# A change to a kernel

A Trainium2 kernel in raw Bass. Each change is traced through the code before it is run; then its result is given, and at the end why.

## The inputs

From the reference program:

~~~python
kernel_name = 'mk_early_fusion_d1_tok_img1024_r4_dc9029'
~~~

The reference program's inputs, by name, type and shape:

~~~text
x: float32 [32, 3, 96, 96]
txt: float32 [32, 77, 256]
L0_tok_Wp: float32 [768, 256]
L0_tok_bp: float32 [256]
L0_tok_ln1_g: float32 [768]
L0_tok_ln1_b: float32 [768]
L0_tok_ln2_g: float32 [256]
L0_tok_ln2_b: float32 [256]
L0_attn_Wq: float32 [256, 256]
L0_attn_Wk: float32 [256, 256]
L0_attn_Wv: float32 [256, 256]
L0_attn_Wproj: float32 [256, 256]
L0_attn_lq1: float32 [16]
L0_attn_lk1: float32 [16]
L0_attn_lq2: float32 [16]
L0_attn_lk2: float32 [16]
L0_ffn_w_gate: float32 [704, 256]
L0_ffn_w_up: float32 [704, 256]
L0_ffn_w_down: float32 [256, 704]
~~~

## The kernel

This version passes the check below. Parts that the changes do not touch are left out, as marked.

~~~python
import math
from contextlib import ExitStack
from functools import partial
import concourse.bass as bass
import numpy as np
from concourse import mybir
F32 = mybir.dt.float32
F32R = mybir.dt.float32r
I32 = mybir.dt.int32
ALU = mybir.AluOpType
ACT = mybir.ActivationFunctionType
AXX = mybir.AxisListType.X
P = 128
NSEQ, C_IN, HW, PATCH = 32, 3, 96, 16
SIDE = HW // PATCH
NIMG = SIDE * SIDE
NTXT = 77
T = NIMG + NTXT
D = 256
KD = D // P
PD = PATCH * PATCH * C_IN
KP = PD // P
NPATCH = NSEQ * NIMG
PT = NPATCH // P
ROWS = NSEQ * T
FT = (ROWS + P - 1) // P
LAST = ROWS - (FT - 1) * P
HX = D + 2
NH = 8
SH = 2 * NH
HD = D // SH
VD = D // NH
GS = 4
NG = SH // GS
CH = P // HD
INTER = 704
KI = (INTER + P - 1) // P
HALF = INTER // 2
# ... lines 39 to 41 left out
LN_EPS = 1e-5
RMS_EPS = float(np.finfo(np.float32).eps)
# ... lines 44 to 48 left out
def after(engine, sem, value):
    if not (isinstance(value, int) and value <= 0):
        engine.wait_ge(sem, value)
def blocks(ap, n):
    return ap.rearrange("p (b e) -> p b e", e=n)
def spread(ap, n):
    return ap.unsqueeze(2).broadcast_to([ap.shape[0], ap.shape[1], n])
def pass_wait(engine, passed):
    engine.sem_inc(passed, 1)
def newton(dve, root_made, step, i, v, r, a, b, rs):
    dve.wait_ge(root_made, i + 1)
    dve.tensor_tensor(a, r, r, ALU.mult).then_inc(step, 1)
    dve.wait_ge(step, 3 * i + 1)
    dve.scalar_tensor_tensor(b, a, -0.5, v, ALU.mult, ALU.mult).then_inc(step, 1)
    dve.wait_ge(step, 3 * i + 2)
    dve.scalar_tensor_tensor(rs, b, 1.5, r, ALU.add, ALU.mult).then_inc(step, 1)
    dve.wait_ge(step, 3 * i + 3)
def early_fusion(nc, patches, txt, wp, bp, g1, b1, g2, b2, wqkv_t, wproj_t, lambdas, wgu, wdown,
                 cos_sin, out):
    h_dram = nc.dram_tensor("h_dram", (NPATCH, D), F32).ap()
    h2_dram = nc.dram_tensor("h2_dram", (FT * P, HX), F32).ap()
    with ExitStack() as ctx:
        def local(stack, name, shape, dt=F32):
            return stack.enter_context(nc.sbuf_tensor(name, shape, dt))
        sb = partial(local, ctx)
        def sem(name):
            return ctx.enter_context(nc.semaphore(name))
        dve_passed, pool_passed = sem("dve_passed"), sem("pool_passed")
        bank4 = ctx.enter_context(nc.psum_tensor("bank4", [P, 4, 512], F32))
        bank2 = ctx.enter_context(nc.psum_tensor("bank2", [P, 2, 512], F32))
        bank_a = ctx.enter_context(nc.psum_tensor("bank_a", [P, 512], F32))
        bank_b = ctx.enter_context(nc.psum_tensor("bank_b", [P, 512], F32))
        ident = sb("ident", [P, P])
        head_rows = sb("head_rows", [P, CH])
        wqkv_hi, wqkv_lo = sb("wqkv_hi", [P, KD, 3 * D], F32R), sb("wqkv_lo", [P, KD, 3 * D], F32R)
        wproj_hi, wproj_lo = sb("wproj_hi", [P, KD, D], F32R), sb("wproj_lo", [P, KD, D], F32R)
# ... lines 85 to 87 left out
        lam = sb("lam", [P, 1])
        def split3(pe, dst, a_hi, a_lo, w_hi, w_lo, chunks):
            passes = [(a, w, k) for k in range(chunks) for a, w in ((a_hi, w_hi), (a_hi, w_lo), (a_lo, w_hi))]
            for n, (a, w, k) in enumerate(passes):
                last = pe.matmul(dst, a(k), w(k), start=(n == 0), stop=(n == len(passes) - 1))
            return last
        part = ExitStack()
        sb = partial(local, part)
# ... lines 96 to 146 left out
        with nc.Block() as block:
# ... lines 148 to 278 left out
            def _(act):
                act.preload_act_table_set("natural_log_exp_and_others")
                def root(v, log, r, s_v, s_log, s_r, i):
                    act.wait_ge(s_v, i + 1)
                    act.activation(log, v, ACT.Ln).then_inc(s_log, 1)
                    act.wait_ge(s_log, i + 1)
                    act.activation(r, log, ACT.Exp, scale=-0.5).then_inc(s_r, 1)
# ... lines 286 to 303 left out
                act.activation(wproj_hi[:], wproj_raw[:], ACT.Copy).then_inc(s_whi, 1)
                act.wait_ge(s_q, 5)
                act.activation(wf[:], wn, ACT.Copy, scale=CODE).then_inc(s_q_act, 1)
                for n, (srcs, dsts) in enumerate(wgroups):
                    act.wait_ge(s_wtr, n + 1)
                    for hi, lo, at, width, rows in dsts:
                        i = act.activation(hi, weight_ps[n % 2][0:rows, at:at + width], ACT.Copy)
                    i.then_inc(s_wev, 1)
            @block.gpsimd
            def _(pool):
                pool.memset(ident[:], 0.0).then_inc(s_ident, 1)
                pool.memset(head_rows[:], 1.0).then_inc(s_ident, 1)
                pool.wait_ge(s_ident, 2)
                pool.affine_select(out=ident[:], in_=ident[:], compare_op=ALU.not_equal, fill=1.0, base=0,
                                   pattern=[[-1, P]], channel_multiplier=1).then_inc(s_ident, 1)
                pool.affine_select(out=head_rows[:], in_=head_rows[:], compare_op=ALU.is_ge, fill=0.0, base=0,
                                   pattern=[[-HD, CH]], channel_multiplier=1).then_inc(s_ident, 1)
                pool.wait_ge(s_ident, 4)
                pool.affine_select(out=head_rows[:], in_=head_rows[:], compare_op=ALU.is_ge, fill=0.0, base=HD - 1,
                                   pattern=[[HD, CH]], channel_multiplier=-1).then_inc(s_ident, 1)
                pool.wait_ge(s_small, 16 * 10)
                def gain(i):
                    after(pool, s_y4, i)
                    pool.wait_ge(s_y2, i + 1)
                    pool.tensor_tensor(y3[:], y2[:], gb2[:, 0, :], ALU.mult).then_inc(s_y3, 1)
                    pool.wait_ge(s_y3, i + 1)
                    after(pool, s_tst, 16 * i)
                    pool.tensor_tensor(y4[:], y3[:], gb2[:, 1, :], ALU.add).then_inc(s_y4, 1)
                gain(0)
                with pool.Fori(1, PT) as i:
                    gain(i)
            @block.tensor
            def _(pe):
                pe.wait_ge(s_wp, 16)
                pe.wait_ge(s_fold, 1)
                for k in range(KP):
                    mm = pe.matmul(bias_ps, b1_wide[:, k, :], wp_sb[:, k, :], start=(k == 0), stop=(k == KP - 1))
                mm.then_inc(s_bias_mm, 1)
                pe.wait_ge(s_ident, 5)
                pe.wait_ge(s_fold, 2)
                def patch_transposes(i):
                    pe.wait_ge(s_pn, i + 1)
                    after(pe, s_pev, i)
                    for k in range(KP):
                        at = k % (KP // 2) * P
                        mm = pe.transpose(bank2[:, k // (KP // 2), at:at + P], pn[:, k * P:(k + 1) * P], ident[:])
                    mm.then_inc(s_ptr, 1)
                def project(i):
                    pe.wait_ge(s_pev, i + 1)
                    after(pe, s_y1, i)
                    for k in range(KP):
                        mm = pe.matmul(tok_ps, p_t[:, k, :], wp_sb[:, k, :], start=(k == 0), stop=(k == KP - 1))
                    mm.then_inc(s_tok, 1)
                patch_transposes(0)
                project(0)
                patch_transposes(1)
                with pe.Fori(1, PT - 1) as i:
                    project(i)
                    patch_transposes(i + 1)
                project(PT - 1)
                pe.wait_ge(s_q, 9)
                pe.wait_ge(s_pad0, 3)
                for n, (srcs, dsts) in enumerate(wgroups):
                    after(pe, s_wlo, 2 + n - 1)
                    for m, (at, w) in enumerate(srcs):
                        mm = pe.transpose(weight_ps[n % 2][:, m * P:(m + 1) * P], wn_pad[:, at:at + P], ident[:])
                    mm.then_inc(s_wtr, 1)
        part.close()
        part = ExitStack()
        sb = partial(local, part)
# ... lines 374 to 466 stand in the diff
                              q_blk[:, c, at:at + GS, :].rearrange("p s t -> p (s t)"),
# ... lines 468 to 474 stand in the diff
                        mm = pe.matmul(pv_ps[s % 2][0:T, s // 2, :], pt[0:T, s, :], v_sb[0:T, s // 2, :],
# ... lines 476 to 530 stand in the diff
                    after(act, m["pv_made"], NG * (b - 1) + g + 1)
# ... lines 532 to 588 stand in the diff
                        table = sn[:, half, :].unsqueeze(1).broadcast_to([T, 2 * SH, HD // 2])
                        pool.tensor_tensor(dst[:, :, half, :], src[:, :, 1 - half, :], table,
                                           ALU.mult).then_inc(m["qk_sin"], 1)
                def mask(b, g):
                    pool.wait_ge(m["exp_made"], NG * b + g + 1)
                    pass_wait(pool, pool_passed)
# ... lines 595 to 722 stand in the diff
        sb = partial(local, part)
        xb, rb = sb("xb", [P, HX]), sb("rb", [P, D])
        xa, x_quot, x_exp, x_small, x_sum, x_code, x_deq = (sb(f"fx_{i}", [P, D]) for i in range(7))
        x_amax, x_short, x_scale, x_inv = (sb(f"fxb_{i}", [P, NB_X]) for i in range(4))
        fx_hi, fx_lo = sb("fx_hi", [P, KD, P], F32R), sb("fx_lo", [P, KD, P], F32R)
        gate, hid, h_quot, h_exp, h_small, h_sum, h_code = (sb(f"fh_{i}", [P, INTER]) for i in range(7))
        h_deq = sb("h_deq", [P, KI * P])
        h_amax, h_short, h_scale, h_inv = (sb(f"fhb_{i}", [P, NB_H]) for i in range(4))
        fh_hi, fh_lo = sb("fh_hi", [P, KI, P], F32R), sb("fh_lo", [P, KI, P], F32R)
        res = sb("res", [P, D])
        gate_ps = bank4[:, 0:2, 0:HALF]
        up_ps = bank4[:, 2:4, 0:HALF]
        down_ps = bank_a[:, 0:D]
        fxt_ps = bank_b[:, 0:KD * P]
        names = ("x_loaded r_loaded stored x_normed x_scales x_quot x_exp x_small x_sum x_coded x_deq xt_made "
                 "xt_high xt_low gate_made up_made silu_made hidden_made h_scales h_quot h_exp h_small h_sum h_coded "
                 "h_deq ht_made ht_high ht_low down_made out_made pad_zeroed")
        f = {n: sem("f_" + n) for n in names.split()}
        def ffn_pipeline(engine, steps):
            steps(-1)
            steps(0)
            with engine.Fori(1, FT - 1) as t:
                steps(t)
            steps(FT - 1)
            steps(FT)
        with nc.Block() as block:
            @block.sync
            def _(sp):
                def load(t):
                    after(sp, f["x_normed"], t)
                    sp.dma_start(xb[:], h2_dram[bass.ds(t * P, P), :]).then_inc(f["x_loaded"], 16)
                def load_residual(t):
                    after(sp, f["out_made"], t)
                    sp.dma_start(rb[:], h2_dram[bass.ds(t * P, P), 0:D]).then_inc(f["r_loaded"], 16)
                def store(t, rows):
                    sp.wait_ge(f["out_made"], t + 1)
                    sp.dma_start(out[bass.ds(t * P, rows), :], res[0:rows, :]).then_inc(f["stored"], 16)
                load(0)
                load(1)
                load_residual(0)
                load(2)
                with sp.Fori(3, FT) as t:
                    load(t)
                    store(t - 3, P)
                    load_residual(t - 2)
                for t in range(FT - 3, FT):
                    store(t, P if t < FT - 1 else LAST)
                    if t < FT - 1:
                        load_residual(t + 1)
                sp.wait_ge(f["stored"], 16 * FT)
            @block.vector
            def _(dve):
                dve.memset(h_deq[:, INTER:KI * P], 0.0).then_inc(f["pad_zeroed"], 1)
                def scales(i, src, amax, short, scale, inv, made, used):
                    dve.tensor_reduce(amax[:], blocks(src[:], BLK), AXX, ALU.max,
                                      apply_absolute_value=True).then_inc(f[made], 1)
                    dve.wait_ge(f[made], 4 * i + 1)
                    dve.tensor_scalar(short[:], amax[:], SHORT / 6.0, MIN_SCALE, ALU.mult, ALU.max).then_inc(f[made], 1)
                    after(dve, f[used], i)
                    dve.tensor_scalar(scale[:], amax[:], -1.0 / (6.0 * CODE), -MIN_SCALE / CODE,
                                      ALU.mult, ALU.min).then_inc(f[made], 1)
                    dve.wait_ge(f[made], 4 * i + 2)
                    dve.reciprocal(inv[:], short[:]).then_inc(f[made], 1)
                def codes(i, quot, exp, small, total, code, s_quot, s_exp, s_small, s_sum, s_coded, used):
# ... lines 787 to 791 left out
                    dve.scalar_tensor_tensor(total[:], exp[:], 1.5, small[:], ALU.max, ALU.add).then_inc(f[s_sum], 1)
# ... lines 793 to 824 left out
                def x_low(t):
                    dve.wait_ge(f["xt_high"], t + 1)
                    dve.tensor_tensor(fx_lo[:].rearrange("p k n -> p (k n)"), fxt_ps,
                                      fx_hi[:].bitcast(F32).rearrange("p k n -> p (k n)"), ALU.subtract).then_inc(f["xt_low"], 1)
                def steps(t):
                    if has(t, -1, FT - 2):
                        x_norm(t + 1)
                    if has(t, 0, FT - 1):
                        hidden(t)
                    if has(t, 1, FT):
                        h_low(t - 1)
                    if has(t, 0, FT - 1):
                        codes(t, h_quot, h_exp, h_small, h_sum, h_code, "h_quot", "h_exp", "h_small", "h_sum", "h_coded", "h_deq")
                    if has(t, 1, FT):
                        add_residual(t - 1)
                    if has(t, -1, FT - 2):
                        x_low(t + 1)
                ffn_pipeline(dve, steps)
            @block.gpsimd
            def _(pool):
# ... lines 845 to 859 left out
                def steps(t):
                    if has(t, -1, FT - 2):
                        x_dequantise(t + 1)
                    if has(t, 0, FT - 1):
                        h_quotient(t)
                        h_dequantise(t)
                ffn_pipeline(pool, steps)
            @block.scalar
            def _(act):
# ... lines 869 to 886 left out
                def x_high(t):
                    act.wait_ge(f["xt_made"], t + 1)
                    after(act, f["up_made"], t)
                    act.activation(fx_hi[:].rearrange("p k n -> p (k n)"), fxt_ps, ACT.Copy).then_inc(f["xt_high"], 1)
                def steps(t):
                    if has(t, -1, FT - 2):
                        x_shrink(t + 1)
                    if has(t, 0, FT - 1):
                        silu(t)
                    if has(t, 1, FT):
                        h_high(t - 1)
                    if has(t, 0, FT - 1):
                        h_shrink(t)
                    if has(t, -1, FT - 2):
                        x_high(t + 1)
                ffn_pipeline(act, steps)
            @block.tensor
            def _(pe):
                def gate_up(t):
                    pe.wait_ge(f["xt_low"], t + 1)
                    after(pe, f["silu_made"], t)
                    hi, lo = (lambda k: fx_hi[:, k, :]), (lambda k: fx_lo[:, k, :])
                    for n in range(4):
# ... lines 910 to 912 left out
                        mm = split3(pe, bank4[:, n, 0:HALF], hi, lo, lambda k: wgu_hi[:, k, cols],
# ... lines 914 to 917 left out
                def h_transposes(t):
                    pe.wait_ge(f["h_deq"], t + 1)
                    after(pe, f["ht_low"], t)
                    for k in range(KI):
                        mm = pe.transpose(bank2[:, k // 4, k % 4 * P:(k % 4 + 1) * P], h_deq[:, k * P:(k + 1) * P], ident[:])
# ... lines 923 to 928 left out
                def x_transposes(t):
                    pe.wait_ge(f["x_deq"], t + 1)
                    after(pe, f["xt_low"], t)
                    for k in range(KD):
                        mm = pe.transpose(fxt_ps[:, k * P:(k + 1) * P], x_deq[:, k * P:(k + 1) * P], ident[:])
                    mm.then_inc(f["xt_made"], 1)
                def steps(t):
                    if has(t, 0, FT - 1):
                        gate_up(t)
                    if has(t, 1, FT):
                        h_transposes(t - 1)
                        down(t - 1)
                    if has(t, -1, FT - 2):
                        x_transposes(t + 1)
# ... lines 943 to 976 left out
~~~

## The check

Each version is built for the chip and then run in the instruction-level simulator with its race detector on. The run must end, and the outputs must be finite and agree with the reference within bounds. A version can fail by a data race, a semaphore race, a deadlock, NaN or inf, wrong values, a read of memory that it has not written, or a refusal by the build. The simulator fills memory that was never written with NaN and refuses most reads of bytes that still belong to an earlier tile.

## Change 1, to the kernel above

~~~diff
--- before.py
+++ after.py
@@ -374,93 +374,97 @@
         hx = sb("hx", [P, D])
         hr = sb("hr", [P, D])
         xn = sb("xn", [P, D])
-        xt_hi, xt_lo = sb("xt_hi", [P, KD, T], F32R), sb("xt_lo", [P, KD, T], F32R)
+        xo_hi, xo_lo = sb("xo_hi", [P, 2 * KD, T], F32R), sb("xo_lo", [P, 2 * KD, T], F32R)
         sq = sb("sq", [P, 2 * D])
-        ssq, vq, rq, nqa, nqb, rsq = (sb(f"qk_{i}", [P, 2 * SH]) for i in range(6))
+        ssq = sb("ssq", [P, 2 * SH])
+        NV = 2 + NH + 2 * SH
+        var, root, root_a, root_b, rstd = (sb(f"var_{i}", [P, NV]) for i in range(5))
+        HEADS, QK = slice(2, 2 + NH), slice(2 + NH, NV)
+        moments = sb("moments", [P, 2, 2])
+        st_in, st_out = sb("st_in", [P, 6]), sb("st_out", [P, 6])
         qkn, qkc, qks, qkr = (sb(f"rope_{i}", [P, 2 * D]) for i in range(4))
         k_t = sb("k_t", [P, KD, T])
         q_blk = sb("q_blk", [P, KD, CH, T])
+        v_next = sb("v_next", [P, D])
         v_sb = sb("v_sb", [P, NH, VD + 1])
         pt = sb("pt", [P, SH, T])
-        s0, rs_1, ratio, eps0 = (sb(f"sum_{i}", [P, NH]) for i in range(4))
+        s0, rs_1, ratio, eps0, ssz = (sb(f"sum_{i}", [P, NH]) for i in range(5))
         w1, z, z2, o = (sb(f"mix_{i}", [P, D]) for i in range(4))
-        ssz, vz, rz, nza, nzb, rsz = (sb(f"hn_{i}", [P, NH]) for i in range(6))
-        ot_hi, ot_lo = sb("ot_hi", [P, KD, T], F32R), sb("ot_lo", [P, KD, T], F32R)
         h2 = sb("h2", [P, HX])
-        st3, ag3, v3, r3, n3a, n3b, rs3 = (sb(f"t3_{i}", [P, n]) for i, n in enumerate((6, 2, 1, 1, 1, 1, 1)))
-        st4, ag4, v4, r4, n4a, n4b = (sb(f"t4_{i}", [P, n]) for i, n in enumerate((6, 2, 1, 1, 1, 1)))
-        mix_ps = bank_a
+        xo_ps = bank_a[:, 0:4 * T].rearrange("p (c t) -> p c t", c=4)
+        proj_ps = bank_a[0:T, 0:D]
         qkt_ps = bank_b[:, 0:4 * T].rearrange("p (c t) -> p c t", c=4)
         qk_ps = bank4[:, 0, :]
         v_ps = bank4[:, 1, 0:D]
         sc_ps = [bank4[:, 2 + i, 0:GS * T] for i in range(2)]
         pv_ps = [bank2[:, i, 0:NH * (VD + 1)].rearrange("p (h d) -> p h d", h=NH) for i in range(2)]
-        names = ("hx_loaded hr_loaded h2_stored ln_stats ln_var ln_log ln_root ln_newton ln_applied "
-                 "xt_made xt_high xt_low qk_made v_made qk_squared qk_sums qk_var qk_log qk_root qk_newton "
-                 "qk_scaled qk_cos qk_sin qk_roped qkt_made kt_copied q_blocked v_copied scores_made "
-                 "exp_made masked pv_made mix_step z_sums z_squared z_var z_log z_root z_newton o_made ot_made "
-                 "ot_high ot_low proj_made h2_added out_stats out_var out_log out_root out_newton h2_ready ones_set")
+        names = ("hx_loaded hr_loaded h2_stored ln_stats out_stats variances root_log root_made newton ln_applied "
+                 "xo_made xo_high xo_low qk_made v_made qk_squared qk_sums qk_var "
+                 "qk_scaled qk_cos qk_sin qk_roped qkt_made kt_copied q_blocked v_staged v_moved scores_made "
+                 "exp_made masked pv_made mix_step z_sums z_squared z_var o_made proj_made h2_added h2_ready ones_set")
         m = {n: sem("a_" + n) for n in names.split()}
+        FIRST, LAST_STEP = -3, NSEQ + 2
         def pipeline(engine, steps):
-            steps(-1)
-            steps(0)
-            steps(1)
-            with engine.Fori(2, NSEQ - 2) as b:
+            for b in range(FIRST, 4):
                 steps(b)
-            steps(NSEQ - 2)
-            steps(NSEQ - 1)
-            steps(NSEQ)
+            with engine.Fori(4, NSEQ - 3) as b:
+                steps(b)
+            for b in range(NSEQ - 3, LAST_STEP + 1):
+                steps(b)
+        def has_roots(b):
+            return has(b, FIRST + 1, LAST_STEP)
         def has(b, lo, hi):
             return not isinstance(b, int) or lo <= b <= hi
+        def seq(b, n):
+            return has(b, -n, NSEQ - 1 - n)
+        def xo_chunks(b):
+            return slice(0 if seq(b, 2) else KD, 2 * KD if seq(b, -2) else KD)
         with nc.Block() as block:
             @block.sync
             def _(sp):
-                def load_x(b):
-                    after(sp, m["ln_applied"], b)
-                    sp.dma_start(hx[0:NIMG, :], h_dram[bass.ds(b * NIMG, NIMG), :]).then_inc(m["hx_loaded"], 16)
-                    sp.dma_start(hx[NIMG:T, :], txt[bass.ds(b * NTXT, NTXT), :]).then_inc(m["hx_loaded"], 16)
-                def load_residual(b):
-                    after(sp, m["h2_added"], b)
-                    sp.dma_start(hr[0:NIMG, :], h_dram[bass.ds(b * NIMG, NIMG), :]).then_inc(m["hr_loaded"], 16)
-                    sp.dma_start(hr[NIMG:T, :], txt[bass.ds(b * NTXT, NTXT), :]).then_inc(m["hr_loaded"], 16)
-                def store(b):
-                    sp.wait_ge(m["h2_ready"], b + 1)
-                    sp.dma_start(h2_dram[bass.ds(b * T, T - 1), :], h2[0:T - 1, :]).then_inc(m["h2_stored"], 16)
-                    sp.dma_start(h2_dram[bass.ds(b * T + T - 1, 1), :], h2[T - 1:T, :]).then_inc(m["h2_stored"], 16)
-                load_x(0)
-                load_x(1)
-                load_residual(0)
-                load_x(2)
-                with sp.Fori(3, NSEQ) as b:
-                    load_x(b)
-                    store(b - 3)
-                    load_residual(b - 2)
-                for b in range(NSEQ - 3, NSEQ):
-                    store(b)
-                    if b < NSEQ - 1:
-                        load_residual(b + 1)
+                def load_rows(dst, b, loaded):
+                    sp.dma_start(dst[0:NIMG, :], h_dram[bass.ds(b * NIMG, NIMG), :]).then_inc(loaded, 16)
+                    sp.dma_start(dst[NIMG:T, :], txt[bass.ds(b * NTXT, NTXT), :]).then_inc(loaded, 16)
+                def steps(b):
+                    if seq(b, -3):
+                        sp.wait_ge(m["h2_ready"], b - 2)
+                        sp.dma_start(h2_dram[bass.ds((b - 3) * T, T - 1), :], h2[0:T - 1, :]).then_inc(m["h2_stored"], 16)
+                        sp.dma_start(h2_dram[bass.ds((b - 3) * T + T - 1, 1), :], h2[T - 1:T, :]).then_inc(m["h2_stored"], 16)
+                    if seq(b, 3):
+                        after(sp, m["ln_applied"], b + 3)
+                        load_rows(hx, b + 3, m["hx_loaded"])
+                    if seq(b, -1):
+                        after(sp, m["h2_added"], b - 1)
+                        load_rows(hr, b - 1, m["hr_loaded"])
+                pipeline(sp, steps)
                 sp.wait_ge(m["h2_stored"], 32 * NSEQ)
             @block.tensor
             def _(pe):
-                def qkv(b):
-                    pe.wait_ge(m["ln_applied"], b + 1)
+                def transposes(b):
                     after(pe, m["h2_added"], b - 2)
-                    for k in range(KD):
-                        mm = pe.transpose(mix_ps[:, k * T:(k + 1) * T], xn[0:T, k * P:(k + 1) * P], ident[0:T, 0:T])
-                    mm.then_inc(m["xt_made"], 1)
-                    pe.wait_ge(m["xt_low"], b + 1)
-                    pe.wait_ge(m["xt_high"], b + 1)
-                    after(pe, m["qk_scaled"], b)
-                    hi, lo = (lambda k: xt_hi[:, k, :]), (lambda k: xt_lo[:, k, :])
-                    split3(pe, qk_ps[0:T, :], hi, lo, lambda k: wqkv_hi[:, k, 0:2 * D],
+                    if seq(b, 2):
+                        pe.wait_ge(m["ln_applied"], b + 3)
+                        for k in range(KD):
+                            mm = pe.transpose(xo_ps[:, k, :], xn[0:T, k * P:(k + 1) * P], ident[0:T, 0:T])
+                    if seq(b, -2):
+                        pe.wait_ge(m["o_made"], b - 1)
+                        for k in range(KD):
+                            mm = pe.transpose(xo_ps[:, KD + k, :], o[0:T, k * P:(k + 1) * P], ident[0:T, 0:T])
+                    mm.then_inc(m["xo_made"], 1)
+                x_hi, x_lo = (lambda k: xo_hi[:, k, :]), (lambda k: xo_lo[:, k, :])
+                o_hi, o_lo = (lambda k: xo_hi[:, KD + k, :]), (lambda k: xo_lo[:, KD + k, :])
+                def qk(b):
+                    pe.wait_ge(m["xo_low"], b + 3)
+                    after(pe, m["qk_scaled"], b + 2)
+                    split3(pe, qk_ps[0:T, :], x_hi, x_lo, lambda k: wqkv_hi[:, k, 0:2 * D],
                            lambda k: wqkv_lo[:, k, 0:2 * D], KD).then_inc(m["qk_made"], 1)
-                    after(pe, m["v_copied"], b)
-                    split3(pe, v_ps[0:T, :], hi, lo, lambda k: wqkv_hi[:, k, 2 * D:3 * D],
+                def v(b):
+                    after(pe, m["v_staged"], b + 2)
+                    split3(pe, v_ps[0:T, :], x_hi, x_lo, lambda k: wqkv_hi[:, k, 2 * D:3 * D],
                            lambda k: wqkv_lo[:, k, 2 * D:3 * D], KD).then_inc(m["v_made"], 1)
                 def scores(b, g):
                     if g == 0:
-                        pe.wait_ge(m["q_blocked"], 2 * b + 2)
-                        pe.wait_ge(m["kt_copied"], b + 1)
+                        pe.wait_ge(m["q_blocked"], b + 1)
                     after(pe, m["exp_made"], NG * b + g - 1)
                     c, at = g // 2, g % 2 * GS
                     pe.matmul(sc_ps[g % 2][0:T, :], k_t[:, c, :],
@@ -468,7 +472,7 @@
                               start=True, stop=True).then_inc(m["scores_made"], 1)
                 def pv(b, g):
                     if g == 0:
-                        pe.wait_ge(m["v_copied"], b + 1)
+                        pe.wait_ge(m["v_moved"], b + 1)
                         after(pe, m["mix_step"], 5 * b)
                     pe.wait_ge(m["masked"], NG * b + g + 1)
                     for s in range(GS * g, GS * (g + 1)):
@@ -476,55 +480,61 @@
                                        start=True, stop=True, skip_group_check=True)
                     mm.then_inc(m["pv_made"], 1)
                 def project(b):
-                    pe.wait_ge(m["o_made"], b + 1)
-                    for k in range(KD):
-                        mm = pe.transpose(mix_ps[:, k * T:(k + 1) * T], o[0:T, k * P:(k + 1) * P], ident[0:T, 0:T])
-                    mm.then_inc(m["ot_made"], 1)
-                    pe.wait_ge(m["ot_low"], b + 1)
-                    split3(pe, mix_ps[0:T, 0:D], lambda k: ot_hi[:, k, :], lambda k: ot_lo[:, k, :],
-                           lambda k: wproj_hi[:, k, :], lambda k: wproj_lo[:, k, :], KD).then_inc(m["proj_made"], 1)
+                    pe.wait_ge(m["xo_low"], b + 3)
+                    split3(pe, proj_ps, o_hi, o_lo, lambda k: wproj_hi[:, k, :],
+                           lambda k: wproj_lo[:, k, :], KD).then_inc(m["proj_made"], 1)
                 def qk_transposes(b):
-                    pe.wait_ge(m["qk_roped"], b + 1)
-                    after(pe, m["q_blocked"], 2 * b)
+                    pe.wait_ge(m["qk_roped"], b + 2)
+                    after(pe, m["q_blocked"], b + 1)
                     for c in range(4):
                         mm = pe.transpose(qkt_ps[:, c, :], qkr[0:T, c * P:(c + 1) * P], ident[0:T, 0:T])
                     mm.then_inc(m["qkt_made"], 1)
                 def steps(b):
-                    if has(b, -1, NSEQ - 2):
-                        qkv(b + 1)
-                    if has(b, 0, NSEQ - 1):
+                    if seq(b, 2) or seq(b, -2):
+                        transposes(b)
+                    if seq(b, 0):
                         scores(b, 0)
                         scores(b, 1)
+                    if seq(b, 2):
+                        qk(b)
+                    if seq(b, 0):
+                        scores(b, 2)
+                        scores(b, 3)
+                    if seq(b, -2):
+                        project(b)
+                    if seq(b, 0):
                         pv(b, 0)
-                    if has(b, 1, NSEQ):
-                        project(b - 1)
-                    if has(b, 0, NSEQ - 1):
-                        scores(b, 2)
                         pv(b, 1)
-                        scores(b, 3)
+                    if seq(b, 1):
+                        qk_transposes(b)
+                    if seq(b, 2):
+                        v(b)
+                    if seq(b, 0):
                         pv(b, 2)
                         pv(b, 3)
-                    if has(b, -1, NSEQ - 2):
-                        qk_transposes(b + 1)
                 pipeline(pe, steps)
             @block.scalar
             def _(act):
                 act.preload_act_table_set("natural_log_exp_and_others")
-                def root(v, r, var, log, made, b):
-                    act.wait_ge(m[var], b + 1)
-                    act.activation(r, v, ACT.Ln).then_inc(m[log], 1)
-                    act.wait_ge(m[log], b + 1)
-                    act.activation(r, r, ACT.Exp, scale=-0.5).then_inc(m[made], 1)
-                def ln_root(b):
-                    root(v3[0:T], r3[0:T], "ln_var", "ln_log", "ln_root", b)
-                def x_high(b):
-                    act.wait_ge(m["xt_made"], b + 1)
-                    after(act, m["v_made"], b)
-                    act.activation(xt_hi[:].rearrange("p k t -> p (k t)"), mix_ps[:, 0:KD * T],
-                                   ACT.Copy).then_inc(m["xt_high"], 1)
+                def roots(b):
+                    if True:
+                        act.wait_ge(m["variances"], b + 3)
+                    if seq(b, 1):
+                        act.wait_ge(m["qk_var"], b + 2)
+                    if seq(b, -2):
+                        act.wait_ge(m["z_var"], b - 1)
+                    act.activation(root[0:T], var[0:T], ACT.Ln).then_inc(m["root_log"], 1)
+                    act.wait_ge(m["root_log"], b + 3)
+                    act.activation(root[0:T], root[0:T], ACT.Exp, scale=-0.5).then_inc(m["root_made"], 1)
+                def xo_high(b):
+                    act.wait_ge(m["xo_made"], b + 3)
+                    after(act, m["v_made"], b + 2)
+                    after(act, m["proj_made"], b - 2)
+                    c = xo_chunks(b)
+                    act.activation(xo_hi[:, c, :], xo_ps[:, c, :], ACT.Copy).then_inc(m["xo_high"], 1)
                 def squares(b):
-                    act.wait_ge(m["qk_made"], b + 1)
-                    after(act, m["qk_sums"], b)
+                    act.wait_ge(m["qk_made"], b + 3)
+                    after(act, m["qk_sums"], b + 2)
                     act.activation(sq[0:T, :], qk_ps[0:T, :], ACT.Square).then_inc(m["qk_squared"], 1)
                 def exps(b, g):
                     act.wait_ge(m["scores_made"], NG * b + g + 1)
@@ -532,57 +542,51 @@
                     act.activation(pt[0:T, GS * g:GS * (g + 1), :].rearrange("p s t -> p (s t)"),
                                    sc_ps[g % 2][0:T, :], ACT.Exp, scale=1.0 / math.sqrt(HD)).then_inc(m["exp_made"], 1)
                 def k_copy(b):
-                    act.wait_ge(m["qkt_made"], b + 1)
-                    after(act, m["scores_made"], NG * b)
+                    act.wait_ge(m["qkt_made"], b + 2)
+                    after(act, m["scores_made"], NG * (b + 1))
                     act.activation(k_t[:], qkt_ps[:, 2:4, :], ACT.Copy).then_inc(m["kt_copied"], 1)
-                def v_copy(b):
-                    act.wait_ge(m["v_made"], b + 1)
-                    after(act, m["pv_made"], NG * b)
-                    if isinstance(b, int) and b == 0:
-                        act.wait_ge(m["ones_set"], 1)
-                    act.activation(v_sb[0:T, :, 0:VD], v_ps[0:T, :].rearrange("p (h d) -> p h d", h=NH),
-                                   ACT.Copy).then_inc(m["v_copied"], 1)
+                def q_blocks(b):
+                    for s in range(CH):
+                        i = act.activation(q_blk[:, :, s, :], qkt_ps[:, 0:KD, :], ACT.Copy, scale=head_rows[:, s:s + 1])
+                    i.then_inc(m["q_blocked"], 1)
+                def v_stage(b):
+                    act.wait_ge(m["v_made"], b + 2)
+                    after(act, m["v_moved"], b + 1)
+                    act.activation(v_next[0:T, :], v_ps[0:T, :], ACT.Copy).then_inc(m["v_staged"], 1)
                 def z_square(b):
-                    act.wait_ge(m["mix_step"], 5 * b + 5)
+                    act.wait_ge(m["mix_step"], 5 * b)
                     act.activation(z2[0:T, :], z[0:T, :], ACT.Square).then_inc(m["z_squared"], 1)
-                def o_high(b):
-                    act.wait_ge(m["ot_made"], b + 1)
-                    after(act, m["proj_made"], b)
-                    act.activation(ot_hi[:].rearrange("p k t -> p (k t)"), mix_ps[:, 0:KD * T],
-                                   ACT.Copy).then_inc(m["ot_high"], 1)
                 def steps(b):
-                    if has(b, -1, NSEQ - 2):
-                        x_high(b + 1)
-                    if has(b, 1, NSEQ):
-                        z_square(b - 1)
-                        root(vz[0:T], rz[0:T], "z_var", "z_log", "z_root", b - 1)
-                    if has(b, -1, NSEQ - 2):
-                        squares(b + 1)
-                    if has(b, 0, NSEQ - 1):
+                    if has_roots(b):
+                        roots(b)
+                    if seq(b, 2) or seq(b, -2):
+                        xo_high(b)
+                    if seq(b, 1):
+                        v_stage(b)
+                    if seq(b, 0):
                         exps(b, 0)
                         exps(b, 1)
-                    if has(b, -1, NSEQ - 2):
-                        root(vq[0:T], rq[0:T], "qk_var", "qk_log", "qk_root", b + 1)
-                    if has(b, 1, NSEQ):
-                        o_high(b - 1)
-                    if has(b, 0, NSEQ - 1):
+                    if seq(b, 2):
+                        squares(b)
+                    if seq(b, 0):
                         exps(b, 2)
                         exps(b, 3)
-                    if has(b, 1, NSEQ):
-                        root(v4[0:T], r4[0:T], "out_var", "out_log", "out_root", b - 1)
-                    if has(b, -2, NSEQ - 3):
-                        ln_root(b + 2)
-                    if has(b, -1, NSEQ - 2):
-                        k_copy(b + 1)
-                        v_copy(b + 1)
-                ln_root(0)
+                    if seq(b, -1):
+                        z_square(b)
+                    if seq(b, 1):
+                        k_copy(b)
+                        q_blocks(b)
                 pipeline(act, steps)
             @block.gpsimd
             def _(pool):
                 sn = trig[0:T, 1, :].rearrange("p (two d) -> p two d", two=2)
+                def join_moments(b):
+                    pool.wait_ge(m["newton"], 3 * b + 9)
+                    pool.tensor_copy(h2[0:T, D:D + 1], moments[0:T, 1, 0:1]).then_inc(m["h2_ready"], 1)
+                    pool.tensor_copy(h2[0:T, D + 1:D + 2], rstd[0:T, 1:2]).then_inc(m["h2_ready"], 1)
                 def sines(b):
-                    pool.wait_ge(m["qk_scaled"], b + 1)
-                    after(pool, m["qk_roped"], b)
+                    pool.wait_ge(m["qk_scaled"], b + 2)
+                    after(pool, m["qk_roped"], b + 1)
                     src = qkn[0:T, :].rearrange("p (h two d) -> p h two d", two=2, d=HD // 2)
                     dst = qks[0:T, :].rearrange("p (h two d) -> p h two d", two=2, d=HD // 2)
                     for half in range(2):
@@ -595,128 +599,145 @@
                     grp = pt[0:T, GS * g:GS * (g + 1), :]
                     pool.affine_select(out=grp, in_=grp, compare_op=ALU.is_ge, fill=0.0, base=0,
                                        pattern=[[0, GS], [1, T]], channel_multiplier=-1).then_inc(m["masked"], 1)
+                def v_move(b):
+                    pool.wait_ge(m["v_staged"], b + 2)
+                    after(pool, m["pv_made"], NG * (b + 1))
+                    if isinstance(b, int) and b == -1:
+                        pool.wait_ge(m["ones_set"], 3)
+                    pool.tensor_copy(v_sb[0:T, :, 0:VD], blocks(v_next[0:T, :], VD)).then_inc(m["v_moved"], 1)
                 def steps(b):
-                    if has(b, 0, NSEQ - 1):
-                        mask(b, 0)
-                        mask(b, 1)
-                    if has(b, -1, NSEQ - 2):
-                        sines(b + 1)
-                    if has(b, 0, NSEQ - 1):
-                        mask(b, 2)
-                        mask(b, 3)
+                    if seq(b, -3):
+                        join_moments(b)
+                    if seq(b, 1):
+                        sines(b)
+                    if seq(b, 0):
+                        for g in range(NG):
+                            mask(b, g)
+                    if seq(b, 1):
+                        v_move(b)
                 pipeline(pool, steps)
             @block.vector
             def _(dve):
                 dve.memset(v_sb[:, :, VD:VD + 1], 1.0).then_inc(m["ones_set"], 1)
-                dve.wait_ge(m["ones_set"], 1)
-                def ln_stats(b):
-                    dve.wait_ge(m["hx_loaded"], 32 * b + 32)
-                    dve.bn_stats(st3[0:T], hx[0:T, :]).then_inc(m["ln_stats"], 1)
-                    dve.wait_ge(m["ln_stats"], 2 * b + 1)
-                    pass_wait(dve, dve_passed)
-                    dve.bn_aggr(ag3[0:T], st3[0:T]).then_inc(m["ln_stats"], 1)
-                    dve.wait_ge(m["ln_stats"], 2 * b + 2)
-                    dve.tensor_scalar(v3[0:T], ag3[0:T, 1:2], LN_EPS, None, ALU.add).then_inc(m["ln_var"], 1)
+                dve.memset(var[:], 1.0).then_inc(m["ones_set"], 1)
+                dve.memset(moments[:], 1.0).then_inc(m["ones_set"], 1)
+                dve.wait_ge(m["ones_set"], 3)
+                def newton_step(b):
+                    dve.wait_ge(m["root_made"], b + 3)
+                    dve.tensor_tensor(root_a[0:T], root[0:T], root[0:T], ALU.mult).then_inc(m["newton"], 1)
+                    dve.wait_ge(m["newton"], 3 * b + 7)
+                    dve.scalar_tensor_tensor(root_b[0:T], root_a[0:T], -0.5, var[0:T], ALU.mult, ALU.mult).then_inc(m["newton"], 1)
+                    dve.wait_ge(m["newton"], 3 * b + 8)
+                    dve.scalar_tensor_tensor(rstd[0:T], root_b[0:T], 1.5, root[0:T], ALU.add, ALU.mult).then_inc(m["newton"], 1)
+                    dve.wait_ge(m["newton"], 3 * b + 9)
                 def ln_apply(b):
-                    newton(dve, m["ln_root"], m["ln_newton"], b, v3[0:T], r3[0:T], n3a[0:T], n3b[0:T], rs3[0:T])
-                    after(dve, m["xt_made"], b)
-                    dve.tensor_scalar(xn[0:T, :], hx[0:T, :], ag3[0:T, 0:1], rs3[0:T], ALU.subtract,
+                    dve.tensor_scalar(xn[0:T, :], hx[0:T, :], moments[0:T, 0, 0:1], rstd[0:T, 0:1], ALU.subtract,
                                       ALU.mult).then_inc(m["ln_applied"], 1)
-                def x_low(b):
-                    dve.wait_ge(m["xt_high"], b + 1)
-                    dve.tensor_tensor(xt_lo[:].rearrange("p k t -> p (k t)"), mix_ps[:, 0:KD * T],
-                                      xt_hi[:].bitcast(F32).rearrange("p k t -> p (k t)"),
-                                      ALU.subtract).then_inc(m["xt_low"], 1)
-                def mix(b):
-                    dve.wait_ge(m["pv_made"], NG * b + NG)
-                    dve.reciprocal(rs_1[0:T, :], pv_ps[1][0:T, :, VD]).then_inc(m["mix_step"], 1)
-                    dve.tensor_copy(s0[0:T, :], pv_ps[0][0:T, :, VD]).then_inc(m["mix_step"], 1)
-                    dve.wait_ge(m["mix_step"], 5 * b + 2)
-                    dve.scalar_tensor_tensor(ratio[0:T, :], s0[0:T, :], lam[0:T, :], rs_1[0:T, :], ALU.mult,
-                                             ALU.mult).then_inc(m["mix_step"], 1)
-                    dve.wait_ge(m["mix_step"], 5 * b + 3)
-                    dve.tensor_tensor(blocks(w1[0:T, :], VD), pv_ps[1][0:T, :, 0:VD], spread(ratio[0:T, :], VD),
-                                      ALU.mult).then_inc(m["mix_step"], 1)
-                    dve.wait_ge(m["mix_step"], 5 * b + 4)
-                    dve.tensor_tensor(blocks(z[0:T, :], VD), pv_ps[0][0:T, :, 0:VD], blocks(w1[0:T, :], VD),
-                                      ALU.subtract).then_inc(m["mix_step"], 1)
-                def head_norm(b):
-                    dve.scalar_tensor_tensor(eps0[0:T, :], s0[0:T, :], LN_EPS, s0[0:T, :], ALU.mult,
-                                             ALU.mult).then_inc(m["z_sums"], 1)
-                    dve.wait_ge(m["z_squared"], b + 1)
-                    dve.tensor_reduce(ssz[0:T, :], blocks(z2[0:T, :], VD), AXX, ALU.add).then_inc(m["z_sums"], 1)
-                    dve.wait_ge(m["z_sums"], 2 * b + 2)
-                    dve.scalar_tensor_tensor(vz[0:T, :], ssz[0:T, :], 1.0 / VD, eps0[0:T, :], ALU.mult,
-                                             ALU.add).then_inc(m["z_var"], 1)
-                    newton(dve, m["z_root"], m["z_newton"], b, vz[0:T, :], rz[0:T, :], nza[0:T, :], nzb[0:T, :], rsz[0:T, :])
+                def o_apply(b):
                     dve.scalar_tensor_tensor(blocks(o[0:T, :], VD), blocks(z[0:T, :], VD), 1.0 - LAMBDA_INIT,
-                                             spread(rsz[0:T, :], VD), ALU.mult, ALU.mult).then_inc(m["o_made"], 1)
-                def qk_norm(b):
-                    dve.wait_ge(m["qk_squared"], b + 1)
-                    dve.tensor_reduce(ssq[0:T, :], blocks(sq[0:T, :], HD), AXX, ALU.add).then_inc(m["qk_sums"], 1)
-                    dve.wait_ge(m["qk_sums"], b + 1)
-                    dve.tensor_scalar(vq[0:T, :], ssq[0:T, :], 1.0 / HD, RMS_EPS, ALU.mult, ALU.add).then_inc(m["qk_var"], 1)
-                def rope(b):
-                    newton(dve, m["qk_root"], m["qk_newton"], b, vq[0:T, :], rq[0:T, :], nqa[0:T, :], nqb[0:T, :], rsq[0:T, :])
-                    dve.tensor_tensor(blocks(qkn[0:T, :], HD), blocks(qk_ps[0:T, :], HD), spread(rsq[0:T, :], HD),
+                                             spread(rstd[0:T, HEADS], VD), ALU.mult, ALU.mult).then_inc(m["o_made"], 1)
+                def scale_qk(b):
+                    dve.tensor_tensor(blocks(qkn[0:T, :], HD), blocks(qk_ps[0:T, :], HD), spread(rstd[0:T, QK], HD),
                                       ALU.mult).then_inc(m["qk_scaled"], 1)
-                    dve.wait_ge(m["qk_scaled"], b + 1)
+                def cosines(b):
+                    dve.wait_ge(m["qk_scaled"], b + 2)
                     dve.tensor_tensor(blocks(qkc[0:T, :], HD), blocks(qkn[0:T, :], HD),
                                       trig[0:T, 0, :].unsqueeze(1).broadcast_to([T, 2 * SH, HD]),
                                       ALU.mult).then_inc(m["qk_cos"], 1)
                 def rope_sum(b):
-                    dve.wait_ge(m["qk_cos"], b + 1)
-                    dve.wait_ge(m["qk_sin"], 2 * b + 2)
-                    after(dve, m["qkt_made"], b)
+                    dve.wait_ge(m["qk_cos"], b + 2)
+                    dve.wait_ge(m["qk_sin"], 2 * b + 4)
+                    after(dve, m["qkt_made"], b + 1)
                     dve.tensor_tensor(qkr[0:T, :], qkc[0:T, :], qks[0:T, :], ALU.add).then_inc(m["qk_roped"], 1)
-                def q_blocks(b):
-                    dve.wait_ge(m["kt_copied"], b + 1)
-                    for c in range(KD):
-                        dve.tensor_tensor(q_blk[:, c, :, :], qkt_ps[:, c, :].unsqueeze(1).broadcast_to([P, CH, T]),
-                                          spread(head_rows[:, :], T), ALU.mult).then_inc(m["q_blocked"], 1)
-                def o_low(b):
-                    dve.wait_ge(m["ot_high"], b + 1)
-                    dve.tensor_tensor(ot_lo[:].rearrange("p k t -> p (k t)"), mix_ps[:, 0:KD * T],
-                                      ot_hi[:].bitcast(F32).rearrange("p k t -> p (k t)"),
-                                      ALU.subtract).then_inc(m["ot_low"], 1)
+                def xo_low(b):
+                    dve.wait_ge(m["xo_high"], b + 3)
+                    c = xo_chunks(b)
+                    dve.tensor_tensor(xo_lo[:, c, :], xo_ps[:, c, :], xo_hi[:, c, :].bitcast(F32),
+                                      ALU.subtract).then_inc(m["xo_low"], 1)
+                def mix(b):
+                    dve.wait_ge(m["pv_made"], NG * b)
+                    dve.reciprocal(rs_1[0:T, :], pv_ps[1][0:T, :, VD]).then_inc(m["mix_step"], 1)
+                    dve.tensor_copy(s0[0:T, :], pv_ps[0][0:T, :, VD]).then_inc(m["mix_step"], 1)
+                    dve.wait_ge(m["mix_step"], 5 * b - 3)
+                    dve.scalar_tensor_tensor(ratio[0:T, :], s0[0:T, :], lam[0:T, :], rs_1[0:T, :], ALU.mult,
+                                             ALU.mult).then_inc(m["mix_step"], 1)
+                    dve.scalar_tensor_tensor(eps0[0:T, :], s0[0:T, :], LN_EPS, s0[0:T, :], ALU.mult,
+                                             ALU.mult).then_inc(m["z_sums"], 1)
+                    dve.wait_ge(m["mix_step"], 5 * b - 2)
+                    dve.tensor_tensor(blocks(w1[0:T, :], VD), pv_ps[1][0:T, :, 0:VD], spread(ratio[0:T, :], VD),
+                                      ALU.mult).then_inc(m["mix_step"], 1)
+                    dve.wait_ge(m["mix_step"], 5 * b - 1)
+                    dve.tensor_tensor(blocks(z[0:T, :], VD), pv_ps[0][0:T, :, 0:VD], blocks(w1[0:T, :], VD),
+                                      ALU.subtract).then_inc(m["mix_step"], 1)
+                def z_sums(b):
+                    dve.wait_ge(m["z_squared"], b)
+                    dve.tensor_reduce(ssz[0:T, :], blocks(z2[0:T, :], VD), AXX, ALU.add).then_inc(m["z_sums"], 1)
+                def z_var(b):
+                    dve.wait_ge(m["z_sums"], 2 * b)
+                    dve.scalar_tensor_tensor(var[0:T, HEADS], ssz[0:T, :], 1.0 / VD, eps0[0:T, :], ALU.mult,
+                                             ALU.add).then_inc(m["z_var"], 1)
+                def qk_sums(b):
+                    dve.wait_ge(m["qk_squared"], b + 3)
+                    dve.tensor_reduce(ssq[0:T, :], blocks(sq[0:T, :], HD), AXX, ALU.add).then_inc(m["qk_sums"], 1)
+                def qk_var(b):
+                    dve.wait_ge(m["qk_sums"], b + 3)
+                    dve.tensor_scalar(var[0:T, QK], ssq[0:T, :], 1.0 / HD, RMS_EPS, ALU.mult, ALU.add).then_inc(m["qk_var"], 1)
                 def residual(b):
-                    dve.wait_ge(m["proj_made"], b + 1)
-                    dve.wait_ge(m["hr_loaded"], 32 * b + 32)
-                    after(dve, m["h2_stored"], 32 * b)
-                    dve.tensor_tensor(h2[0:T, 0:D], mix_ps[0:T, 0:D], hr[0:T, :], ALU.add).then_inc(m["h2_added"], 1)
-                    dve.wait_ge(m["h2_added"], b + 1)
-                    dve.bn_stats(st4[0:T], h2[0:T, 0:D]).then_inc(m["out_stats"], 1)
-                    dve.wait_ge(m["out_stats"], 2 * b + 1)
-                    pass_wait(dve, dve_passed)
-                    dve.bn_aggr(ag4[0:T], st4[0:T]).then_inc(m["out_stats"], 1)
-                    dve.wait_ge(m["out_stats"], 2 * b + 2)
-                    dve.tensor_scalar(v4[0:T], ag4[0:T, 1:2], LN_EPS, None, ALU.add).then_inc(m["out_var"], 1)
-                def out_scale(b):
-                    newton(dve, m["out_root"], m["out_newton"], b, v4[0:T], r4[0:T], n4a[0:T], n4b[0:T], h2[0:T, D + 1:D + 2])
-                    dve.tensor_copy(h2[0:T, D:D + 1], ag4[0:T, 0:1]).then_inc(m["h2_ready"], 1)
+                    dve.wait_ge(m["proj_made"], b - 1)
+                    dve.wait_ge(m["hr_loaded"], 32 * b - 32)
+                    after(dve, m["h2_stored"], 32 * b - 64)
+                    dve.tensor_tensor(h2[0:T, 0:D], proj_ps, hr[0:T, :], ALU.add).then_inc(m["h2_added"], 1)
+                def out_sums(b):
+                    dve.wait_ge(m["h2_added"], b - 1)
+                    dve.bn_stats(st_out[0:T], h2[0:T, 0:D]).then_inc(m["out_stats"], 1)
+                def ln_sums(b):
+                    dve.wait_ge(m["hx_loaded"], 32 * b + 128)
+                    dve.bn_stats(st_in[0:T], hx[0:T, :]).then_inc(m["ln_stats"], 1)
+                def variances(b):
+                    if seq(b, 3):
+                        dve.wait_ge(m["ln_stats"], 2 * b + 7)
+                        pass_wait(dve, dve_passed)
+                        dve.bn_aggr(moments[0:T, 0, :], st_in[0:T]).then_inc(m["ln_stats"], 1)
+                    if seq(b, -2):
+                        dve.wait_ge(m["out_stats"], 2 * b - 3)
+                        pass_wait(dve, dve_passed)
+                        dve.bn_aggr(moments[0:T, 1, :], st_out[0:T]).then_inc(m["out_stats"], 1)
+                        dve.wait_ge(m["out_stats"], 2 * b - 2)
+                    if seq(b, 3):
+                        dve.wait_ge(m["ln_stats"], 2 * b + 8)
+                    dve.tensor_scalar(var[0:T, 0:2], moments[0:T, :, 1], LN_EPS, None, ALU.add).then_inc(m["variances"], 1)
                 def steps(b):
-                    if has(b, -1, NSEQ - 2):
-                        x_low(b + 1)
-                    if has(b, 1, NSEQ):
-                        mix(b - 1)
-                        head_norm(b - 1)
-                    if has(b, -1, NSEQ - 2):
-                        qk_norm(b + 1)
-                        rope(b + 1)
-                        rope_sum(b + 1)
-                    if has(b, 1, NSEQ):
-                        o_low(b - 1)
-                        residual(b - 1)
-                    if has(b, -2, NSEQ - 3):
-                        ln_stats(b + 2)
-                    if has(b, 1, NSEQ):
-                        out_scale(b - 1)
-                    if has(b, -2, NSEQ - 3):
-                        ln_apply(b + 2)
-                    if has(b, -1, NSEQ - 2):
-                        q_blocks(b + 1)
-                ln_stats(0)
-                ln_apply(0)
+                    if has_roots(b):
+                        newton_step(b)
+                    if seq(b, 2):
+                        ln_apply(b)
+                    if seq(b, -2):
+                        o_apply(b)
+                    if seq(b, 1):
+                        scale_qk(b)
+                        cosines(b)
+                    if seq(b, 2) or seq(b, -2):
+                        xo_low(b)
+                    if seq(b, -1):
+                        mix(b)
+                    if seq(b, 1):
+                        rope_sum(b)
+                    if seq(b, 2):
+                        qk_sums(b)
+                    if seq(b, -2):
+                        residual(b)
+                    if seq(b, -1):
+                        z_sums(b)
+                    if seq(b, 3):
+                        ln_sums(b)
+                    if seq(b, 2):
+                        qk_var(b)
+                    if seq(b, -2):
+                        out_sums(b)
+                    if seq(b, -1):
+                        z_var(b)
+                    if has(b, FIRST, LAST_STEP - 1):
+                        variances(b)
                 pipeline(dve, steps)
         part.close()
         part = ExitStack()
~~~

### Trace

1. Diff in order.
- Buffers: `xt_*` and `ot_*` become `xo_hi`/`xo_lo` with four chunks. One `var`/`root`/`root_a`/`root_b`/`rstd` set of NV = 2+8+32 = 42 columns replaces the separate statistics. `moments`, `st_in`, `st_out` and `v_next` are new.
- PSUM: `xo_ps` (4*113 = 452 floats) and `proj_ps` share `bank_a`. The other banks keep their roles.
- Loop: `FIRST` = -3, `LAST_STEP` = 34, Fori over 4..28, and `seq(b, n)` limits b to -n..31-n.
- Sync: `load_x`, `load_residual` and `store` become `steps(b)`, with waits on `h2_ready`, `ln_applied` and `h2_added`.
- Tensor: `transposes`, `qk`, `v` and `project` are restaged, with waits on `xo_low` and `v_staged`.
- Scalar: joint `roots`, `xo_high`, `q_blocks` and `v_stage`.
- Pool: `join_moments` writes two columns of `h2`, and `v_move` is new.
- Vector: joint `newton_step`, `variances` and split sums. `out_scale` is gone.

2. Loop coverage. Every engine unrolls -3..3, loops over 4..28 and unrolls 29..34. For a register b, `has` returns True for everything. On 4..28 the tightest ranges are `seq(b,3)` = -3..28 and `seq(b,-3)` = 3..34, and both contain the loop.

3. Is the joint root fed correctly? `variances` runs at -3..33, giving count b+4 after step b. `roots(b)` waits for b+3: 1 at b=-2, 13 at b=10 and 37 at b=34. `qk_var` has count b+3 after step b, and `roots` waits for b+2, the previous step. `z_var` has count b, and `roots` waits for b-1. Columns not yet computed hold 1.0 from `dve.memset(var[:], 1.0)`, and `moments` has its own memset. Both are covered by `dve.wait_ge(m["ones_set"], 3)`, so the logs are finite.

4. Can `var` be overwritten while ScalarE reads it? All writes in step b follow `dve.wait_ge(m["root_made"], b + 3)`, which follows both activations of `roots(b)`. At b=-3 there is no reader yet. Newton waits are 1, 2, 3 at b=-2 and 37, 38, 39 at b=10, matching three increments per step.

5. `bank_a`. `transposes(b)` waits for `h2_added` at b-2. `residual(b-1)` produces exactly that count, since b=2 gives count 1. `project(b)` overwrites the transposed data only after `xo_low` reaches b+3. `xo_low` itself follows `xo_high` through its wait, so both readers have finished. At b=2 the numbers are: `transposes` 0, `xo_made` 5, `project` waits for 5, and `residual` waits for `proj_made` 1. They agree.

6. `xo_hi` reuse: `xo_high(b)` waits for `v_made` b+2, which is `v(b-1)`, and for `proj_made` b-2, which is `project(b-1)`. The `qk` matmuls precede `v` on the tensor queue. `xo_lo` is written after `xo_high`, so it inherits those waits.

7. Q/K and V. `scale_qk(b)` gives count b+2, and `qk(b)` waits for that before rewriting `qk_ps`. `k_copy(b)` waits for `qkt_made` b+2 and `scores_made` 4(b+1), and `q_blocks` follows on the same queue. `scores(b,0)` waits for `q_blocked` b+1, made by step b-1. The K copy is earlier on ScalarE than the increment, and the skill page on PSUM describes that engine's queue as strict FIFO. `v_stage(b)` waits for `v_made` b+2, and `v(b)` waits for `v_staged` b+2. `v_move(b)` waits for `pv_made` 4(b+1). `pv(b,0)` waits for `v_moved` b+1, which is `v_move(b-1)`. These close.

8. Input side. `load_rows(hx, b + 3, ...)` leaves `hx_loaded` at 32(b+4), and `ln_sums(b)` waits for 32b+128. The overwrite waits for `ln_applied` b+3, the count of `ln_apply(b)`. `xn` is rewritten after `xo_low(b-1)`, hence after its transposes. The residual load at step b waits for `h2_added` b-1, the count of `residual(b)`, while `residual(b)` needs 32(b-1) of `hr_loaded`, reached in step b-1.

9. `h2` output. `join_moments(b)` waits for `newton` 3b+9, then issues two copies:
`pool.tensor_copy(h2[0:T, D:D + 1], ...).then_inc(m["h2_ready"], 1)` and
`pool.tensor_copy(h2[0:T, D + 1:D + 2], ...).then_inc(m["h2_ready"], 1)`.
So `h2_ready` rises by two per sequence: 2 after step 3, 4 after step 4, and 2(b-2) after step b. The sync side has `sp.wait_ge(m["h2_ready"], b - 2)`. Does any other wait cover the second copy?

10. At b=3 the sync queue waits for 1, and the first Pool copy alone meets it. The two DMAs that follow read `h2[0:T - 1, :]` and `h2[T - 1:T, :]`, both HX = 258 columns wide, including D+1 = 257. The second Pool copy is writing column 257 then. The sync queue's other waits before the store concern `ln_applied` and `h2_added` of earlier steps, which do not depend on the copy. Nothing orders the two accesses.

11. At b=4 the wait is for 2, already met by step 3. The store of sequence 1 can be issued as soon as the sync queue arrives, without waiting for `join_moments(4)`. The preceding residual load waits for `h2_added` 2 in step 3, that is b-1 = 2, made by `residual(3)`, so columns 0..D-1 have been written. Columns 256 and 257 may still be the previous sequence's. At b=10 the wait is for 8 while step 9 already leaves 14. The gap grows with b.

12. Consequence upstream: `after(dve, m["h2_stored"], 32 * b - 64)` in `residual(b)` names the store of step b (32(b-2)). A correct store would also prove that `join_moments(b)` had read `moments` and `rstd` before `variances(b)` and the next Newton step rewrite them. With the early store that proof is lost.

13. Deadlock? Too low a threshold only releases early. Final `h2_stored` is 32*32, which the last wait names. Semaphore race? Both increments come from Pool in queue order, and reaching 1 means the first copy, so the unordered thing is the memory access.

14. Weighing. The first conflict met is the step 3 store against the Pool write of `h2` column 257, unordered on every schedule. Stale or unwritten values in that column are a consequence that depends on timing. The forecast is a data race reported on `h2`.

Verdict before the run: it fails with a data race (chance of passing: 3 in 100).

### Result

The version failed with a data race.

~~~text
RaceCondition: Single-core race (core 0)
READ(h2) without proper synchronization with prior op WRITE(h2) which is Pool instruction #54, but this READ is only synchronized with Pool instructions through #53. The current op is SDMA packets on HWDGE queue of SP (qSPDynamicHW) engines 0,1,2,3,4,5,6,7,8,9,10,11,12,13,14,15 (#50 on engine 0).
Prior Instruction I-1680 :  PL TensorCopy out=[dt.float32@h2_set+257:[[258, 113], [1, 1]]] in=[dt.float32@var_4_set+1:[[42, 113], [1, 1]]]  update:S[a_h2_ready]++1
Current Instruction I-565 :  SP DMACopy wait:S[a_h2_ready]>=1 out=[dt.float32@h2_dram_set:[[258, 112], [1, 258]]] in=[dt.float32@h2_set:[[258, 112], [1, 258]]] queue=qSPDynamicHW mode=Copy oob_is_err=True cce_op=AluOpType.bypass single_packet=False ant_dge_precooked=True  update:S[a_h2_stored]+=16
~~~

## Trying a fix

Steps 9 and 10 found it. Pool instruction #54, I-1680, is the second `join_moments` copy, into `h2` column 257. SP DMACopy I-565 reads all 258 columns after `a_h2_ready` >=1, which proves only #53. The store must wait for both increments of each sequence, `2 * (b - 2)`.

~~~diff
--- before.py
+++ after.py
@@ -428,5 +428,5 @@
                 def steps(b):
                     if seq(b, -3):
-                        sp.wait_ge(m["h2_ready"], b - 2)
+                        sp.wait_ge(m["h2_ready"], 2 * b - 4)
                         sp.dma_start(h2_dram[bass.ds((b - 3) * T, T - 1), :], h2[0:T - 1, :]).then_inc(m["h2_stored"], 16)
                         sp.dma_start(h2_dram[bass.ds((b - 3) * T + T - 1, 1), :], h2[T - 1:T, :]).then_inc(m["h2_stored"], 16)
~~~

The waits become 2 at b=3, 16 at b=10 and 64 at b=34, exactly the totals after `join_moments(b)`. Both copies then precede both store DMAs, and `residual(b)` again protects `moments` and `rstd` through `h2_stored`. The stricter wait forms no cycle: `join_moments(b)` needs only `newton_step(b)`, which precedes `residual(b)` on Vector. A fault elsewhere that the early stop hid is the main remaining risk; a pass is likely. Chance of passing: 90 in 100.

The patched version deadlocked.

~~~text
DeadlockException: Deadlock detected!
simulate(): machine quiescent with 32 timeline(s) still parked — deadlock:
  core 0 I-1166: parked on DeviceAcquire { device: Engine { engine: PE, component: WAIT_STAGE }, role: OTHER, parts: DeviceParts { mask: 65535, mode: 0 } }
  core 0 I-1166: parked on SemWait { wait: SyncWait { sync_type: semaphore, id: 171, ant_name: Some("a_exp_made"), wait_mode: sem_ge_imm, wait_value: Some(125), wait_reg: None }, receive_overhead_ns: 29 }
  core 0 I-1168: parked on DeviceAcquire { device: Engine { engine: PE, component: WAIT_STAGE }, role: OTHER, parts: DeviceParts { mask: 65535, mode: 0 } }
  core 0 I-1170: parked on DeviceAcquire { device: Engine { engine: PE, component: WAIT_STAGE }, role: OTHER, parts: DeviceParts { mask: 65535, mode: 0 } }
[cut]
~~~

### A second try, on top of the first

The first cause stands: the race on `h2` is gone, and a deadlock that it hid now shows. The message is cut; what is printed has PE parked on `a_exp_made` 125. From 4b + g - 1, that is `scores(31, 2)`, which needs `exps(31, 0)`. On Scalar, `xo_high(31)` comes first and waits for `v_made` b + 2 = 33. `v` runs only under `seq(b, 2)`, for -2..29, so 32 is its final count. The added wait in the joint `xo_high` set this off, since that function runs on through step 33 for the output chunks. From step 30 `xo_chunks` leaves out the chunks that `v` reads, so the wait belongs under `seq(b, 2)`. The `proj_made` wait still guards the output chunks. No other printed wait of this block exceeds its producer's final count.

~~~diff
--- before.py
+++ after.py
@@ -529,5 +529,6 @@
                 def xo_high(b):
                     act.wait_ge(m["xo_made"], b + 3)
-                    after(act, m["v_made"], b + 2)
+                    if seq(b, 2):
+                        after(act, m["v_made"], b + 2)
                     after(act, m["proj_made"], b - 2)
                     c = xo_chunks(b)
~~~

Steps -2..29 keep their `v_made` waits, the last for 31. Steps 30 to 33 write only chunks 2 and 3, whose previous readers are covered by `proj_made` 28 to 31. The matmuls of `v` read chunks 0 and 1 alone, so no reader is left unordered. Scalar reaches `exps(31, 0)` and PE gets 125. The remaining tail counts close on recount: `xo_low` 36, `root_made` 37, `h2_ready` 64. Wrong values or a late race remain possible. Chance of passing: 89 in 100.

The patched version passed the check.

The third run confirms both edits together: no race on `h2` and no park at PE's 125. The printed part of the deadlock message does not show where Scalar was parked; its wait for 33 is read from the code, and the pass bears it out. The patched version was not run on a chip. The patch cures both faults: thresholds now match what the producers signal, with each store waiting for both Pool copies. It gives up no part of the change, and the printed code shows no further place to mend.

## Why change 1 failed

The rule comes from the code and message: an awaited count must be reachable only after the last write it stands for, unless another wait orders that write before the read. Before the change, `newton` waited for its own write of column D+1, then one copy carried the sequence's only `h2_ready` increment.

A chip would be harmed: a completed first copy does not show that the second has landed, and from b=4 the wait of 2 is already met by step 3, so stale moments could be stored (not run).

The second rule is that an awaited count must not exceed its producer's final count. Before, `x_high` ran only for sequences 0..31 and waited for at most 31.

The trace in hindsight. Steps 9 and 10 decided the race, and the first run confirmed it. Steps 11 and 12, the early release at b=4 and the lost proof for `moments` and `rstd`, were not run on their own; the full count in the patched version removes both.

Step 6 is false at the tail: "waits for `v_made` b+2, which is `v(b-1)`". At b=31 there is no `v(30)`. Step 13's sentence "Too low a threshold only releases early" holds for `h2_ready`, but as the whole answer to "Deadlock?" it misses a threshold that is too high by one. The second run showed that hang, once the race no longer stopped the simulation first.

To carry over. When a change moves writes to another engine and puts an increment on each, recount increments per trip against the consumer's threshold. When it restages a loop, test each wait on the drain trips, after its producer's last run.
